# Transformer blocks with linear attention, softmax attention and MLPs over 1024 tokens

A Trainium2 kernel in raw Bass, and a series of changes to it. Each change is traced through the code, then its result is given.

The kernel runs 1024 tokens of width 256 through a chunked linear attention, gated MLPs and two causal softmax attentions with 16 heads. Each softmax pass splits q and k into three bf16 parts, writes them to DRAM and gathers them into `qr` and `kr`, where 96 rows give the scores and rows 96 to 98 carry the subtracted row maximum. It covers eight blocks of four heads by 512 queries: TensorE forms scores, VectorE takes maxima, GpSimd splits each maximum into three bf16 parts in `m3`, TensorE transposes them, ScalarE copies them to one of two `m3T` slots, and the sync queue moves them into `qr`. TensorE, ScalarE and VectorE walk one precomputed list, `ORDER`, in these passes. All ordering between engines and DMAs is by hand-counted semaphores.

## The inputs

The reference program's inputs, by name, type and shape:

~~~text
L0_attn_x: float32 [1, 1024, 256]
L0_attn_Wq: float32 [256, 256]
L0_attn_bq: float32 [256]
L0_attn_Wk: float32 [256, 256]
L0_attn_bk: float32 [256]
L0_attn_Wv: float32 [256, 256]
L0_attn_bv: float32 [256]
L0_attn_Wg: float32 [256, 256]
L0_attn_bg: float32 [256]
L0_attn_Wo: float32 [256, 256]
L0_attn_bo: float32 [256]
L0_ffn_gate_W_packed: int32 [2048, 128]
L0_ffn_gate_scales: float32 [2048, 8]
L0_ffn_up_W_packed: int32 [2048, 128]
L0_ffn_up_scales: float32 [2048, 8]
L0_ffn_down_W_packed: int32 [256, 1024]
L0_ffn_down_scales: float32 [256, 64]
L0_c: float32 [1, 256]
L0_wmod: float32 [256, 1536]
L1_attn_Wq: float32 [256, 256]
L1_attn_bq: float32 [256]
L1_attn_Wk: float32 [256, 256]
L1_attn_bk: float32 [256]
L1_attn_Wv: float32 [256, 256]
L1_attn_bv: float32 [256]
L1_attn_Wo: float32 [256, 256]
L1_attn_bo: float32 [256]
L1_ffn_ln1_w: float32 [256]
L1_ffn_ln2_w: float32 [256]
L1_ffn_Wq: float32 [256, 256]
L1_ffn_Wk: float32 [256, 256]
L1_ffn_Wv: float32 [256, 256]
L1_ffn_Wo: float32 [256, 256]
L1_ffn_A: float32 [256, 16]
L1_ffn_B: float32 [16, 1024]
L1_ffn_W_in_base: float32 [1024, 256]
L1_ffn_W_up_base: float32 [1024, 256]
L1_ffn_W_down: float32 [256, 1024]
L1_c: float32 [1, 256]
L1_wmod: float32 [256, 1536]
~~~

## The kernel

This version passes the check below. Parts that the changes do not touch are left out, as marked.

~~~python
from contextlib import ExitStack
import numpy as np
import concourse.bass as bass
from concourse import mybir
ALU = mybir.AluOpType
ACT = mybir.ActivationFunctionType
AX = mybir.AxisListType.X
F32 = mybir.dt.float32
F32R = mybir.dt.float32r
BF16 = mybir.dt.bfloat16
I32 = mybir.dt.int32
U16 = mybir.dt.uint16
P = 128
T = 1024
D = 256
H = 16
DH = D // H
NT = T // P
KC = D // P
HALF = 512
NH = T // HALF
CHUNK = 64
F0, F1 = 2048, 1024
FC = (F0 // P, F1 // P)
FC_BASE = (0, F0 // P)
R = 16
VW = P + 8
PARTS_ROWS = 96
NEG = -1.0e30
GROUPS = H // 4
BLOCKS = [(g, c) for c in range(NH) for g in range(GROUPS)]
# ... lines 32 to 41 left out
BANKS = p1_banks()
BANKS_END = [max(i for i, x in enumerate(BANKS) if x[0] == blk) + 1 for blk in range(len(BLOCKS))]
STEPS = [(blk, g, c, kt) for blk, (g, c) in enumerate(BLOCKS) for kt in range(4 * c + 4)]
STEPS_END = [max(i for i, x in enumerate(STEPS) if x[0] == blk) + 1 for blk in range(len(BLOCKS))]
FULL = [blk for blk, (g, c) in enumerate(BLOCKS) if c == 1]
SPARE = len(STEPS) - 12
def p2_cols(c, kt):
    q0 = max(kt * P, c * HALF)
    return q0, (c + 1) * HALF - q0
def is_diag(c, kt):
    return kt // 4 == c
WT_BANK = (6, 7, 6, 7, 6, 6, 7, 0, 1, 6, 7, 0)
KV_BANK = (2, 3, 6)
RING = 3
# ... lines 56 to 67 left out
    def in_ring(what, i, cost):
        nonlocal used, pe
        b = used % RING
        pe = max(pe, freed[b]) + cost
        order.append((what, i, b, holder[b]))
        holder[b] = (what, i)
        used += 1
        return b
# ... lines 76 to 88 left out
    def ready_value():
        if values == len(STEPS) or (values, 1) not in ex:
            return None
        blk, _, c, kt = STEPS[values]
        return max(ex[(values, 1)] + hop, copied if kt == 0 else 0.0)
# ... lines 94 to 155 left out
ORDER = attention_order()
def build(nc, a, out):
    ctx = ExitStack()
    with ctx:
        def sb(name, shape, dt=F32):
            return ctx.enter_context(nc.sbuf_tensor(name, shape, dt))
        def sem(name):
            return ctx.enter_context(nc.semaphore(name))
        def overlay(*groups):
            made, most, size = [], 0, {F32: 4, F32R: 4, I32: 4, BF16: 2, U16: 2}
            for group in groups:
                with ExitStack() as e:
                    made.append([e.enter_context(nc.sbuf_tensor(*x)) for x in group])
                most = max(most, sum(int(np.prod(x[1][1:])) * size[x[2]] for x in group))
            sb("hold_" + groups[0][0][0], [P, most // 4], F32)
            return made
# ... lines 172 to 191 left out
        ((packed, wf_hi, wf_lo, wd, nib, sgn, dbl, r16, gl, it, it_hi, it_lo), (_, v1, g, qT, cum, km), (nat,),
         (qr, kr)) = overlay(
            [("packed", [P, 3 * F0], I32), ("wf_hi", [P, 2, 6 * P], F32R), ("wf_lo", [P, 2, 6 * P], F32R),
             ("wd", [P, 2, 6 * P], F32), ("nib", [P, 2, 3 * P], U16), ("sgn", [P, 2, 3 * P], U16),
             ("dbl", [P, 2, 3 * P], BF16), ("r16", [P, 3 * P], U16), ("gl", [P, 2, HALF], F32),
             ("it", [P, 2, HALF], F32), ("it_hi", [P, 2, HALF], F32R), ("it_lo", [P, 2, HALF], F32R)],
            [("packed_", [P, 3 * F0], I32), ("v1", [P, NT, 2, VW], F32), ("g", [P, NT, D], F32),
             ("qT", [P, KC, T], F32), ("cum", [P, 4, 2, VW], F32), ("km", [P, 2, 2, VW], F32)],
            [("nat", [P, 3 * F0], F32)],
            [("qr", [P, NH, H, HALF], BF16), ("kr", [P, NH, H, HALF], BF16)])
        (qk,), (pt,), (parts3,) = overlay([("qk", [P, NT, 2 * D], F32)], [("pt", [P, 4, 2, HALF], F32)],
                                          [("parts3", [P, 2, 3, T], BF16)])
        part_sets = [[parts[:, 0], parts[:, 1], other[:, 0], other[:, 1]] for other in (parts2, parts3)]
        t1 = sb("t1", [P, 2, HALF])
        t2 = sb("t2", [P, 2, HALF])
        osb = t1
        (bqk0, bv0, bg0), (rb,) = overlay(
            [("bqk0", [P, 2 * D], F32), ("bv0", [P, D], F32), ("bg0", [P, D], F32)],
            [("rb", [P, T], F32)])
# ... lines 211 to 229 left out
        identb = sb("identb", [P, P], BF16)
        ones = sb("ones", [P, P])
        bd = sb("bd", [P, VW])
        minus1 = sb("minus1", [P, 1])
        tri = sb("tri", [P, P], BF16)
        rc = sb("rc", [P, 2, 2, 8])
        mx = sb("mx", [P, 2, 4, 4, 2])
        m16 = sb("m16", [P, 2, 4, 4])
        mr = sb("mr", [P, 4, 4])
        m3 = sb("m3", [P, 2, 3, 4, 4], BF16)
        m3T = sb("m3T", [P, 2, P], BF16)
        rd = sb("rd", [P, 4, 4])
        a_nat = sb("a_nat", [P, KC, R])
        a_rep = sb("a_rep", [P, KC, 96])
        a_hi = sb("a_hi", [P, KC, 96], F32R)
        a_lo = sb("a_lo", [P, KC, 96], F32R)
        woa = sb("woa", [P, KC, 96])
        b_raw = sb("b_raw", [P, F1])
        psum = ctx.enter_context(nc.psum_tensor("psum", [P, 8, HALF], F32))
        bank = [psum[:, i, :] for i in range(8)]
        scr = nc.dram_tensor("parts_scratch", [4, P, 3, T], BF16, kind="Internal").ap()
# ... lines 251 to 265 left out
        S = {n: sem(n) for n in names}
        block = ctx.enter_context(nc.Block())
        @block.sync
        def _(sp):
            def load(dst, src, s):
                sp.dma_start(dst, src).then_inc(S[s], 16)
            xin = a["L0_attn_x"].rearrange("o (t p) d -> p (o t) d", p=P)
            load(x[:, 0:4, :], xin[:, 0:4, :], "ld_x")
# ... lines 274 to 304 left out
            load(a_nat[:, :, :], a["L1_ffn_A"].rearrange("(o p) r -> p o r", p=P), "ld_a")
            sp.wait_ge(S["b_zero"], 1)
            for i in range(3):
                load(b_raw[32 * i:32 * i + R, :], a["L1_ffn_B"], "ld_b")
            sp.wait_ge(S["mod_mm"], 2)
            load(wmod1[:, :, :], a["L1_wmod"].rearrange("(c p) n -> p c n", p=P), "ld_wmod1")
            sp.wait_ge(S["wt_t"], 9)
            for i, n in enumerate("qkvo"):
                load(raw[:, i], a[f"L1_ffn_W{n}"].rearrange("(o p) k -> p o k", p=P), "ld_raw2")
            def parts_out(l, half, dt):
                for is_k in range(2):
                    w2 = 2 * dt + is_k
                    tok = slice(half * HALF, (half + 1) * HALF)
                    sp.wait_ge(S["sp_l"], 8 * l + 4 * half + w2 + 1)
                    sp.dma_start(scr[w2, :, :, tok], part_sets[l][w2][:, :, tok]).then_inc(S[f"pw{dt}"], 16)
            def spread(l, half, dt):
                tok = slice(half * HALF, (half + 1) * HALF)
                sp.wait_ge(S[f"pw{dt}"], 16 * (4 * l + 2 * half + 2))
                for is_k, (dst, order) in enumerate([(qr, (0, 1, 0, 1, 0, 2)), (kr, (1, 1, 2, 2, 0, 1))]):
                    for slot, part in enumerate(order):
                        sp.dma_start(dst[slot:PARTS_ROWS:6, half, 8 * dt:8 * dt + 8, :],
                                     scr[2 * dt + is_k, :, part, tok].rearrange("(h d) t -> d h t", d=DH)
                                     ).then_inc(S[f"qr_ld{2 * half + dt}"], 16)
            def row_max(l, blk):
                n = len(BLOCKS) * l + blk
                g, c = BLOCKS[blk]
                sp.wait_ge(S["m_c"], n + 1)
                sp.dma_start(qr[PARTS_ROWS:PARTS_ROWS + 3, c, 4 * g:4 * g + 4, :].rearrange("p h t -> p (h t)"),
                             m3T[0:48, n % 2, :]).then_inc(S[f"m_ld{n % 2}"], 16)
            for l in range(2):
                parts_out(l, 0, 0)
                spread(l, 0, 0)
                parts_out(l, 0, 1)
                spread(l, 0, 1)
                parts_out(l, 1, 0)
                parts_out(l, 1, 1)
                row_max(l, 0)
                spread(l, 1, 0)
# ... lines 343 to 345 left out
                for blk in range(3, len(BLOCKS)):
                    row_max(l, blk)
            sp.wait_ge(S["s2"], 2 * 2 * len(STEPS))
            sp.wait_ge(S["p1_s"], 2 * len(BANKS))
            for f in range(FC[1]):
                for m, n in enumerate(["W_in_base", "W_up_base"]):
# ... lines 352 to 356 left out
            for v in range(4):
                sp.wait_ge(S["x_upd"], 12 + v + 1)
                sp.dma_start(xout[:, 2 * v:2 * v + 2, :], x[:, 2 * v:2 * v + 2, :]).then_inc(S["out_done"], 16)
            sp.wait_ge(S["out_done"], 64)
        @block.tensor
        def _(pe):
            def mm3(dst, st_hi, st_lo, mv_hi, mv_lo, first, last):
                pe.matmul(dst, st_hi, mv_hi, start=first, stop=False)
                pe.matmul(dst, st_hi, mv_lo, start=False, stop=False)
                return pe.matmul(dst, st_lo, mv_hi, start=False, stop=last)
# ... lines 367 to 375 left out
            def layer_norm(n):
                for u in range(4):
# ... lines 378 to 384 left out
                    m.then_inc(S["ln_t"], 1)
            def token_major(t, dst, c0, c1):
                for kc in range(KC):
                    m = mm3(dst, h_hi[:, kc, t * P:(t + 1) * P], h_lo[:, kc, t * P:(t + 1) * P],
                            w_hi[:, kc, c0:c1], w_lo[:, kc, c0:c1], kc == 0, kc == KC - 1)
                return m
            def attention_transposes(k):
                for u in range(4):
                    half, dt = divmod(u, 2)
                    pe.wait_ge(S["att_w"], 8 * k + (4 * half + 4 if k == 0 else 8))
                    for j in range(4):
                        m = pe.transpose(bank[(6, 7, 0, 1)[u]][:, j * P:(j + 1) * P],
                                         att[:, 4 * half + j, dt * P:(dt + 1) * P], ident[:, :])
                    m.then_inc(S["att_t"], 1)
# ... lines 399 to 435 left out
            def mlp_in(f, n):
                i, half = divmod(n, 2)
                N = 2 * FC_BASE[f] + n
# ... lines 439 to 461 left out
            def mlp_down(f, n):
                i, half = divmod(n, 2)
                N = 2 * FC_BASE[f] + n
# ... lines 465 to 482 left out
            pe.transpose(bank[4][:, 0:7 * KC], vrow[:, :], ident[0:7 * KC, 0:7 * KC]).then_inc(S["vec_t"], 1)
            def modulation(wmod, l, b, j):
                for kc in range(KC):
                    m = pe.matmul(bank[b][:, j:j + 1], wmod[:, kc, j * P:(j + 1) * P], silc[:, l, kc:kc + 1],
                                  start=kc == 0, stop=kc == KC - 1)
                return m
# ... lines 489 to 512 left out
            m.then_inc(S["mod_mm"], 1)
            def q_transpose(t):
                pe.wait_ge(S["el_f"], t + 1)
                if t >= 2:
                    pe.wait_ge(S["q_e"], t - 1)
                elif t == 0:
                    pe.wait_ge(S["ln_f"], 4)
                for dt in range(KC):
                    m = pe.transpose(bank[t % 2][:, dt * P:(dt + 1) * P], qk[:, t, dt * P:(dt + 1) * P], ident[:, :])
                m.then_inc(S["q_t"], 1)
            def kv_pair(t):
                pe.wait_ge(S["el_f"], t + 1)
                if t == 1:
                    pe.wait_ge(S["cu"], 1)
                elif t > 1:
                    pe.wait_ge(S["kmd"], 2 * t - 2)
                for f in range(2):
                    for r in range(2):
                        rows = slice(CHUNK * r, CHUNK * (r + 1))
                        m = pe.matmul(bank[KV_BANK[(2 * t + r) % 3]][:, f * VW:(f + 1) * VW],
                                      qk[rows, t, D + f * P:D + (f + 1) * P], v1[rows, t, f, :], start=True, stop=True)
                m.then_inc(S["kv"], 2)
            def out_pair(t):
                pe.wait_ge(S["cu"], 2 * t + 2)
                pe.wait_ge(S["q_e"], t + 1)
                if t >= 2:
                    pe.wait_ge(S["ca"], t - 1)
                for f in range(2):
                    for r in range(2):
                        c = 2 * t + r
                        rows = slice(CHUNK * r, CHUNK * (r + 1))
                        m = pe.matmul(bank[4 + t % 2][rows, f * VW:(f + 1) * VW],
                                      qT[:, f, c * CHUNK:(c + 1) * CHUNK], cum[:, c % 4, f, :], start=True, stop=True)
                m.then_inc(S["oc"], 2)
            pe.wait_ge(S["const_ok"], 1)
            pe.wait_ge(S["v_b"], 8)
            pe.wait_ge(S["g_b"], 8)
            pe.wait_ge(S["mod_cp"], 2)
            q_transpose(0)
            kv_pair(0)
            for t in range(NT):
                if t >= 2:
                    if t == 2:
                        pe.wait_ge(S["ld_wmod1"], 16)
                    m = modulation(wmod1, 1, 7, t - 2)
                    if t == 7:
                        m.then_inc(S["mod_mm"], 1)
                if t + 1 < NT:
                    q_transpose(t + 1)
                    kv_pair(t + 1)
                out_pair(t)
            pe.wait_ge(S["q_e"], 8)
            pe.wait_ge(S["mod_cp"], 3)
            attention_transposes(0)
            pe.wait_ge(S["ld_raw1"], 64)
            for i in range(2):
                pe.wait_ge(S["at_e"], i + 1)
                weight(5 + i, raw[:, i])
            pe.wait_ge(S["ca"], 8)
            out_projection(0)
# ... lines 573 to 599 left out
            for w in range(8):
# ... lines 601 to 604 left out
                for j in range(4):
                    c0 = is_k * D + dt * P
                    m = pe.transpose(bank[w % 4][:, j * P:(j + 1) * P], qk[:, 4 * half + j, c0:c0 + P], ident[:, :])
                m.then_inc(S["qt"], 1)
            def attention(l):
                pe.wait_ge(S["sp_r"], 8 * l + 8)
# ... lines 611 to 624 left out
                for what, i, *at in ORDER:
                    if what == "max":
                        blk, g, c, qt, ch, w, h0, k = BANKS[i]
                        if (g // 2, c) not in loaded:
                            loaded.append((g // 2, c))
                            pe.wait_ge(S[f"qr_ld{2 * c + g // 2}"], 16 * 12 * (l + 1))
                        bank_free(at[1])
                        diag = ch == qt // 4
                        for j in range(k):
                            h = 4 * g + h0 + j
                            b = bank[at[0]][:, j * w:(j + 1) * w]
                            m = pe.matmul(b, qr[0:PARTS_ROWS, c, h, (qt - 4 * c) * P:(qt - 4 * c + 1) * P],
                                          kr[0:PARTS_ROWS, ch, h, 0:w], start=True, stop=not diag)
                            if diag:
                                m = pe.matmul(b[:, w - P:w], identb[:, :], tri[:, :], start=False, stop=True)
                        m.then_inc(S["p1_s"], 1)
                    elif what == "rowmax":
                        n = len(BLOCKS) * l + i
                        pe.wait_ge(S["m_step"], 4 * n + 4)
                        bank_free(at[1])
                        pe.transpose(bank[at[0]][:, :].bitcast(BF16)[0:48, 0:P],
                                     m3[:, n % 2, :, :, :].rearrange("p a b c -> p (a b c)"), identb[:, :]
                                     ).then_inc(S["m_t"], 1)
                    elif what == "score":
                        blk, gp, c, kt = STEPS[i]
                        n = 2 * (len(STEPS) * l + i) + at[0]
                        q0, w = p2_cols(c, kt)
                        if kt == 0 and at[0] == 0:
                            nb = len(BLOCKS) * l + blk
                            pe.wait_ge(S[f"m_ld{nb % 2}"], 16 * (nb // 2 + 1))
                        if i >= 1:
                            pe.wait_ge(S["ex"], n - 1)
                        for j in range(2):
                            h = 4 * gp + 2 * at[0] + j
                            m = pe.matmul(bank[4 + 2 * at[0] + j][:, 0:w], kr[0:PARTS_ROWS + 3, kt // 4, h, (kt % 4) * P:(kt % 4 + 1) * P],
                                          qr[0:PARTS_ROWS + 3, c, h, q0 - c * HALF:HALF], start=True, stop=not is_diag(c, kt))
                            if is_diag(c, kt):
                                m = pe.matmul(bank[4 + 2 * at[0] + j][:, 0:P], tri[:, :], identb[:, :],
                                              start=False, stop=True)
                        m.then_inc(S["s2"], 1)
                    elif what == "value":
                        blk, gp, c, kt = STEPS[i]
                        n = 2 * (len(STEPS) * l + i)
                        q0, w = p2_cols(c, kt)
                        pe.wait_ge(S["ex"], n + 2)
# ... lines 670 to 716 left out
            for w in range(8):
# ... lines 718 to 722 left out
                for kc in range(KC):
                    c0 = is_k * D + dt * P
                    m = mm3(bank[w % 4][:, :], w_hi[:, kc, c0:c0 + P], w_lo[:, kc, c0:c0 + P],
                            h_hi[:, kc, tok], h_lo[:, kc, tok], kc == 0, kc == KC - 1)
                m.then_inc(S["qt"], 1)
            pe.wait_ge(S["rb_ok"], 2)
            for t in range(NT):
# ... lines 730 to 755 left out
        def _(act):
            def weight_hi(i, dst, off):
                act.wait_ge(S["wt_t"], i + 1)
                act.copy(dst[:, :, off:off + D], bank[WT_BANK[i]][:, :].rearrange("p (c k) -> p c k", c=KC)
                         ).then_inc(S["wt_hi"], 1)
            def layer_norm_std(n):
                act.wait_ge(S["ln_ve"], n + 1)
                act.activation(sd[:, :], ve[:, :], ACT.Sqrt).then_inc(S["ln_sd"], 1)
            def layer_norm_mod(n):
                l, second = divmod(n, 2)
# ... lines 766 to 782 left out
            def projected(k):
                act.wait_ge(S["mod_ok"], k + 2)
                for u in range(4):
                    half, dt = divmod(u, 2)
                    act.wait_ge(S["wo_m"], 4 * k + u + 1)
                    act.activation(y[:, dt, half * HALF:(half + 1) * HALF], bank[2 + u][:, :], ACT.Identity,
                                   scale=gate[:, k, 4 + dt:5 + dt], bias=gbo[:, k, dt:dt + 1]).then_inc(S["ysem"], 1)
            def v_copy(l):
                for t in range(NT):
                    act.wait_ge(S["vj"], 8 * (l + 1) + t + 1)
                    if l == 0 and t == 0:
                        act.wait_ge(S["vp_ones"], 1)
                    act.copy(vp[:, t, :, 0:DH], bank[5 + 2 * (t % 2)][:, 0:D].rearrange("p (h d) -> p h d", h=H)
                             ).then_inc(S["vp_e"], 1)
            def split(l):
                def middle(w):
                    act.wait_ge(S["sp_r"], 8 * l + w + 1)
                    half, n = divmod(w, 4)
                    act.copy(part_sets[l][n][:, (1, 2)[n % 2], half * HALF:(half + 1) * HALF], rest[:, w % 2, :]
                             ).then_inc(S["sp_m"], 1)
                for w in range(9):
                    if w < 8:
                        half, n = divmod(w, 4)
                        act.wait_ge(S["qt"], 8 * l + w + 1)
                        if l == 1 and w == 0:
                            for dt in range(2):
                                act.wait_ge(S[f"pw{dt}"], 16 * 4)
                        act.copy(part_sets[l][n][:, (0, 1)[n % 2], half * HALF:(half + 1) * HALF], bank[w % 4][:, :]
                                 ).then_inc(S["sp_h"], 1)
                    if w >= 1:
                        middle(w - 1)
            def mlp_operand_hi(u):
                half, dt = divmod(u, 2)
                act.wait_ge(S["h_f"], u + 1)
                act.copy(h_hi[:, dt, half * HALF:(half + 1) * HALF], t2[:, u % 2, :]).then_inc(S["h_hi_s"], 1)
            def attention(l):
                act.activation(sd[:, 0:1], minus1[:, :], ACT.Exp)
                for what, i, *at in ORDER:
                    if what == "score":
                        blk, gp, c, kt = STEPS[i]
                        n = 2 * (len(STEPS) * l + i) + at[0]
                        w = p2_cols(c, kt)[1]
                        if i == 0 and at[0] == 0:
                            for dt in range(2):
                                act.wait_ge(S[f"pw{dt}"], 16 * (4 * l + 4))
                        act.wait_ge(S["s2"], n + 1)
                        if n >= 4:
                            act.wait_ge(S["pv"], n - 3)
                        b = 4 + 2 * at[0]
                        act.activation(pt[:, n % 4, :, 0:w], psum[:, b:b + 2, 0:w], ACT.Exp, scale=0.25
                                       ).then_inc(S["ex"], 1)
                        if l == 1 and at[0] == 1 and i - SPARE in (1, 3, 5, 7):
                            mlp_operand_hi((i - SPARE) // 2)
                    elif what == "rowmax":
                        n = len(BLOCKS) * l + i
                        act.wait_ge(S["m_t"], n + 1)
                        if n >= 2:
                            act.wait_ge(S[f"m_ld{n % 2}"], 16 * (n // 2))
                        act.copy(m3T[0:48, n % 2, :], bank[at[0]][:, :].bitcast(BF16)[0:48, 0:P]
                                 ).then_inc(S["m_c"], 1)
                    elif what == "copy":
                        n = 8 * l + i
                        act.wait_ge(S["pv"], 2 * (len(STEPS) * l + STEPS_END[i]))
                        if n >= 2:
                            act.wait_ge(S["ot"], n - 1)
                        act.copy(osb[:, n % 2, :], bank[3][:, :]).then_inc(S["ob"], 1)
            def mlp_weights_hi(f, i):
                n = FC_BASE[f] + i
                if n >= 2:
                    act.wait_ge(S["fdn"], 2 * (n - 1))
                for k, (b, c0, c1) in enumerate([(6, 0, 512), (7, 512, 768)]):
                    act.wait_ge(S["wf_t"], 2 * n + k + 1)
                    act.copy(wf_hi[:, i % 2, c0:c1], bank[b][:, 0:c1 - c0]).then_inc(S["wf_h"], 1)
            def mlp(f, func):
                units = 2 * FC[f]
                for n in range(units + 1):
                    N = 2 * FC_BASE[f] + n
# ... lines 860 to 879 left out
            for t in range(NT):
                act.wait_ge(S["rp_add"], t + 1)
                act.activation(t1[:, t % 2, :], qk[:, t, :], ACT.Exp, bias=minus1[:, :]).then_inc(S["el_ex"], 1)
            act.wait_ge(S["g_b"], 8)
            act.activation(g[:, :, :], g[:, :, :], ACT.Sigmoid).then_inc(S["sg"], 1)
# ... lines 885 to 923 left out
            act.wait_ge(S["ss_ve"], 1)
            act.activation(sd[:, :], ve[:, :], ACT.Sqrt).then_inc(S["ss_sd"], 1)
            for half in range(2):
                act.wait_ge(S["rb_m"], half + 1)
# ... lines 928 to 947 left out
        def _(ve_):
            dve = ve_
            def weight_lo(i, n, off):
                dve.wait_ge(S["wt_hi"], i + 1)
                dve.tensor_tensor(w_lo[:, :, off:off + D], bank[WT_BANK[i]][:, :].rearrange("p (c k) -> p c k", c=KC),
                                  w_hi[:, :, off:off + D].bitcast(F32), ALU.subtract).then_inc(S["wt_lo"], 1)
            def layer_norm_stats(n, t0):
                for t in range(t0, t0 + 2):
# ... lines 956 to 963 left out
            def layer_norm(n):
                dve.wait_ge(S["ln_mv"], 8 * n + 8)
                dve.tensor_scalar(ve[:, :], mv[:, :, 1], 1e-5, None, ALU.add).then_inc(S["ln_ve"], 1)
                dve.wait_ge(S["ln_sd"], n + 1)
                dve.reciprocal(rs[:, :], sd[:, :]).then_inc(S["ln_rs"], 1)
                dve.wait_ge(S["ln_rs"], n + 1)
                for t in range(NT):
                    dve.tensor_scalar(xn[:, t, :], x[:, t, :], mv[:, t, 0:1], rs[:, t:t + 1],
                                      ALU.subtract, ALU.mult).then_inc(S["ln_xn"], 1)
            def halves(n):
                for u in range(5):
                    if u < 4:
                        half, dt = divmod(u, 2)
                        dve.wait_ge(S["ln_f"], 4 * n + u + 1)
                        tok = slice(half * HALF, (half + 1) * HALF)
                        dve.tensor_copy(h_hi[:, dt, tok], hT[:, dt, tok]).then_inc(S["ln_hi"], 1)
                    if u >= 1:
                        half, dt = divmod(u - 1, 2)
                        dve.wait_ge(S["ln_hi"], 4 * n + u)
                        tok = slice(half * HALF, (half + 1) * HALF)
                        dve.tensor_tensor(h_lo[:, dt, tok], hT[:, dt, tok], h_hi[:, dt, tok].bitcast(F32),
                                          ALU.subtract).then_inc(S["ln_hl"], 1)
            def modulation_copy(i, l, b, c0, c1):
                dve.wait_ge(S["mod_mm"], i + 1)
                dve.tensor_copy(mod[:, l, c0:c1], bank[b][:, c0:c1]).then_inc(S["mod_cp"], 1)
            def modulation_first():
                modulation_copy(0, 0, 5, 0, 4)
                dve.wait_ge(S["mod_cp"], 1)
                dve.tensor_scalar(onep[:, 0, 0:4], mod[:, 0, 0:4], 1.0, None, ALU.add).then_inc(S["mod_ok"], 1)
            def modulation_rest(l):
# ... lines 994 to 996 left out
                dve.tensor_scalar(gtmp[:, 0, l, :], mod[:, l, :], 0.0, 2.0, ALU.is_ge, ALU.mult)
                dve.tensor_scalar(gtmp[:, 1, l, :], mod[:, l, :], -1.0, None, ALU.mult).then_inc(S["mod_1"], 1)
                dve.wait_ge(S["mod_1"], 3 * l + 1)
                dve.tensor_tensor(gtmp[:, 2, l, :], gtmp[:, 1, l, :], mod[:, l, :], ALU.max).then_inc(S["mod_1"], 1)
# ... lines 1001 to 1009 left out
            def pairs(ap, l, i):
                if l == 0:
                    return ap.rearrange("p (h j two) -> p h j two", h=2 * H, two=2)[:, :, :, i]
                return ap.rearrange("p (h two j) -> p h two j", h=2 * H, two=2)[:, :, i, :]
            def rope_cos(l, t):
                dve.wait_ge(S["qk_b"], 8 * l + t + 1)
                if t >= 2:
                    dve.wait_ge(S["el_f" if l == 0 else "rp_add"], t - 1 if l == 0 else 8 + t - 1)
                dve.tensor_tensor(t1[:, t % 2, :].rearrange("p (h d) -> p h d", d=DH),
                                  qk[:, t, :].rearrange("p (h d) -> p h d", d=DH),
                                  rope_c[:, l, t, :].unsqueeze(1).to_broadcast([P, 2 * H, DH]), ALU.mult
                                  ).then_inc(S["rp_t1"], 1)
            def rope_add(l, t):
                dve.wait_ge(S["rp_t1"], 8 * l + t + 1)
                dve.wait_ge(S["rp_t2"], 8 * l + t + 1)
                dve.scalar_tensor_tensor(qk[:, t, :], t1[:, t % 2, :], 1.0 - l, t2[:, t % 2, :], ALU.add, ALU.add
                                         ).then_inc(S["rp_add"], 1)
# ... lines 1027 to 1030 left out
                    dve.tensor_tensor(x[:, 2 * v:2 * v + 2, :], bank[6 + v % 2][:, :].rearrange("p (t d) -> p t d", t=2),
                                      x[:, 2 * v:2 * v + 2, :], ALU.add).then_inc(S["x_upd"], 1)
                    if r < 3 and v >= 1:
                        layer_norm_stats(r + 1, 2 * v - 2)
                if r < 3:
                    layer_norm_stats(r + 1, 6)
            def split(l):
                for w in range(9):
                    if w < 8:
                        half, n = divmod(w, 4)
                        dve.wait_ge(S["sp_h"], 8 * l + w + 1)
                        if w >= 2:
                            dve.wait_ge(S["sp_l"], 8 * l + w - 1)
                        dve.tensor_tensor(rest[:, w % 2, :], bank[w % 4][:, :],
                                          part_sets[l][n][:, (0, 1)[n % 2], half * HALF:(half + 1) * HALF], ALU.subtract
                                          ).then_inc(S["sp_r"], 1)
                    if w >= 1:
                        half, n = divmod(w - 1, 4)
                        tok = slice(half * HALF, (half + 1) * HALF)
                        dve.wait_ge(S["sp_m"], 8 * l + w)
                        dve.tensor_tensor(part_sets[l][n][:, (2, 0)[n % 2], tok], rest[:, (w - 1) % 2, :],
                                          part_sets[l][n][:, (1, 2)[n % 2], tok], ALU.subtract).then_inc(S["sp_l"], 1)
            def scaled_product(u, w, f_sem, ok_sem, ok_base):
                half, dt = divmod(u, 2)
                tok = slice(half * HALF, (half + 1) * HALF)
                dve.wait_ge(S["rb_ok"], half + 1)
                if u >= 2:
                    dve.wait_ge(S[ok_sem], ok_base + u - 1)
                dve.scalar_tensor_tensor(t2[:, u % 2, :], hT[:, dt, tok], vec[:, w, dt:dt + 1], rb[:, tok],
                                         ALU.mult, ALU.mult).then_inc(S[f_sem], 1)
            def scaled_low(u, hi_sem, ok_sem):
                half, dt = divmod(u, 2)
                tok = slice(half * HALF, (half + 1) * HALF)
                dve.wait_ge(S[hi_sem], u + 1)
                dve.tensor_tensor(h_lo[:, dt, tok], t2[:, u % 2, :], h_hi[:, dt, tok].bitcast(F32),
                                  ALU.subtract).then_inc(S[ok_sem], 1)
            def low_rank_halves():
                dve.wait_ge(S["a_rep_ok"], 2)
# ... lines 1069 to 1087 left out
            def attention(l):
                for what, i, *at in ORDER:
                    if what == "max":
                        n = len(BANKS) * l + i
                        blk, g, c, qt, ch, w, h0, k = BANKS[i]
                        nb = len(BLOCKS) * l + blk
                        dve.wait_ge(S["p1_s"], n + 1)
                        if i == (BANKS_END[blk - 1] if blk else 0) and nb >= 2:
                            dve.wait_ge(S["m_step"], 4 * (nb - 1))
                        dst = mx[:, nb % 2, h0:h0 + k, qt - 4, ch] if c else m16[:, nb % 2, h0:h0 + k, qt]
                        dve.tensor_reduce(dst, bank[at[0]][:, 0:k * w].rearrange("p (k w) -> p k w", k=k), AX, ALU.max
                                          ).then_inc(S["p1_mx"], 1)
                        if c and i == BANKS_END[blk] - 1:
                            dve.wait_ge(S["p1_mx"], n + 1)
                            dve.tensor_reduce(m16[:, nb % 2, :, :], mx[:, nb % 2, :, :, :], AX, ALU.max
                                              ).then_inc(S["m_max"], 1)
                    elif what == "score" and l == 1 and at[0] == 0 and i >= SPARE:
                        mlp_operands(i - SPARE)
                    elif what == "out":
                        gp, c = BLOCKS[i]
                        n = 8 * l + i
                        dve.wait_ge(S["ot"], n + 1)
                        if n:
                            dve.wait_ge(S["att_w"], 8 + n)
                        b = bank[at[0]][:, :].rearrange("p (t h d) -> p t h d", t=4, h=4)
                        dve.reciprocal(rd[:, :, :], b[:, :, :, DH]).then_inc(S["at_r"], 1)
                        dve.wait_ge(S["at_r"], n + 1)
                        dve.tensor_tensor(att[:, 4 * c:4 * c + 4, 4 * gp * DH:4 * (gp + 1) * DH].rearrange(
                            "p t (h d) -> p t h d", h=4), b[:, :, :, 0:DH],
                            rd[:, :, :].unsqueeze(3).to_broadcast([P, 4, 4, DH]), ALU.mult).then_inc(S["att_w"], 1)
            def dequantise_bits(i):
                g2 = packed[:, 0:2 * F0].bitcast(U16).rearrange("p (m f k two) -> p m f k two", m=2, f=FC[0], two=2)
# ... lines 1120 to 1145 left out
            def mlp_weights_lo(f, i):
                n = FC_BASE[f] + i
                if n >= 2:
                    dve.wait_ge(S["fdn"], 2 * (n - 1))
                for k, (b, c0, c1) in enumerate([(6, 0, 512), (7, 512, 768)]):
                    dve.wait_ge(S["wf_h"], 2 * n + k + 1)
                    dve.tensor_tensor(wf_lo[:, i % 2, c0:c1], bank[b][:, 0:c1 - c0],
                                      wf_hi[:, i % 2, c0:c1].bitcast(F32), ALU.subtract).then_inc(S["wf_l"], 1)
            def mlp(f):
                units = 2 * FC[f]
                for n in range(units):
                    N = 2 * FC_BASE[f] + n
# ... lines 1158 to 1177 left out
            def elu_add(t):
                dve.wait_ge(S["el_ex"], t + 1)
                dve.scalar_tensor_tensor(qk[:, t, :], t1[:, t % 2, :], 1.0, qk[:, t, :], ALU.min, ALU.max
                                         ).then_inc(S["el_f"], 1)
# ... lines 1182 to 1197 left out
            def denominators(t):
                dve.wait_ge(S["oc"], 2 * t + 2)
                if t:
                    dve.wait_ge(S["cr"], t)
                b = bank[4 + t % 2][:, 0:2 * VW].rearrange("p (f e) -> p f e", f=2)
                dve.tensor_scalar(rc[:, 0, :, :], b[:, :, P:VW], 1e-6, None, ALU.add).then_inc(S["cd"], 1)
            def reciprocals(t):
                dve.wait_ge(S["cd"], t + 1)
                if t:
                    dve.wait_ge(S["ca"], t)
                dve.reciprocal(rc[:, 1, :, :], rc[:, 0, :, :]).then_inc(S["cr"], 1)
            def normalise(t):
                dve.wait_ge(S["cr"], t + 1)
                b = bank[4 + t % 2][:, 0:2 * VW].rearrange("p (f e) -> p f e", f=2)
                dve.tensor_tensor(att[:, t, :].rearrange("p (f h d) -> p f h d", f=2, h=8),
                                  b[:, :, 0:P].rearrange("p f (h d) -> p f h d", h=8),
                                  rc[:, 1, :, :].unsqueeze(3).to_broadcast([P, 2, 8, DH]), ALU.mult
                                  ).then_inc(S["ca"], 1)
# ... lines 1216 to 1294 left out
            for half in range(2):
                dve.wait_ge(S["ha_m"], half + 1)
                dve.wait_ge(S["z_ok"], half + 1)
                dve.scalar_tensor_tensor(t2[0:96, half, :], t1[0:96, half, :], 0.1, bank[half][0:96, :],
                                         ALU.mult, ALU.mult).then_inc(S["mm_f"], 1)
                dve.wait_ge(S["mm_f"], half + 1)
                tok = slice(half * HALF, (half + 1) * HALF)
                dve.tensor_copy(m_hi[0:96, tok], t2[0:96, half, :]).then_inc(S["mm_h"], 1)
                dve.wait_ge(S["mm_h"], half + 1)
                dve.tensor_tensor(m_hi[64:96, tok], t2[64:96, half, :], m_hi[64:96, tok].bitcast(F32), ALU.subtract
                                  ).then_inc(S["mm_ok"], 1)
            mlp(1)
            for u in range(4):
                half, dt = divmod(u, 2)
                dve.wait_ge(S["fdn"], 2 * (FC[0] + FC[1]) - 1 + half)
                tok = slice(half * HALF, (half + 1) * HALF)
                dve.tensor_tensor(hT[:, dt, tok], bank[u][:, :], hT[:, dt, tok], ALU.add).then_inc(S["fs"], 1)
            update(3)
        @block.gpsimd
        def _(pool):
# ... lines 1315 to 1321 left out
            pool.wait_ge(S["ident_ok"], 1)
            pool.tensor_scalar(identb[:, :], ident[:, :], 1.0, None, ALU.mult).then_inc(S["ident_ok"], 1)
            blocks = bd[:, 0:P].rearrange("p (h d) -> p h d", d=DH)
            pool.affine_select(out=blocks, in_=blocks, compare_op=ALU.is_ge, fill=0.0, base=0,
# ... lines 1326 to 1337 left out
            def rope_sin(l, t):
                pool.wait_ge(S["qk_b"], 8 * l + t + 1)
                if t >= 2:
                    pool.wait_ge(S["el_f" if l == 0 else "rp_add"], t - 1 if l == 0 else 8 + t - 1)
                for i in range(2):
                    if l == 0:
                        v = [z.rearrange("p (h j two) -> p h two j", h=2 * H, two=2) for z in (t2[:, t % 2, :], qk[:, t, :])]
                        s = rope_s[:, l, t, :].rearrange("p (j two) -> p two j", two=2)[:, i, :]
                    else:
                        v = [z.rearrange("p (h two j) -> p h two j", h=2 * H, two=2) for z in (t2[:, t % 2, :], qk[:, t, :])]
                        s = rope_s[:, l, t, :].rearrange("p (two j) -> p two j", two=2)[:, i, :]
                    q = pool.tensor_tensor(v[0][:, :, i, :], v[1][:, :, 1 - i, :],
                                           s.unsqueeze(1).to_broadcast([P, 2 * H, DH // 2]), ALU.mult)
                q.then_inc(S["rp_t2"], 1)
# ... lines 1352 to 1360 left out
            for t in range(NT):
                pool.wait_ge(S["ca"], t + 1)
                pool.tensor_tensor(att[:, t, :], att[:, t, :], g[:, t, :], ALU.mult).then_inc(S["att_w"], 1)
            def mlp(f):
                def scale(i):
# ... lines 1366 to 1380 left out
                for n in range(2 * FC[f]):
                    N = 2 * FC_BASE[f] + n
# ... lines 1383 to 1385 left out
                    pool.tensor_tensor(it_lo[:, N % 2, :], it[:, N % 2, :], it_hi[:, N % 2, :].bitcast(F32),
                                       ALU.subtract).then_inc(S["it_l"], 1)
                    if n % 2 == 1 and f == 0 and n // 2 + 2 < FC[f]:
                        scale(n // 2 + 2)
            pool.wait_ge(S["s4"], 1)
            mlp(0)
            for t in range(NT):
                rope_sin(1, t)
            pool.wait_ge(S["rp_t2"], 16)
            pool.memset(kr[PARTS_ROWS:PARTS_ROWS + 3, :, :, :].bitcast(F32),
                        float(np.array([0xBF80BF80], np.uint32).view(np.float32)[0])).then_inc(S["kr_ones"], 1)
            pool.wait_ge(S["kr_ones"], 1)
            def attention(l):
                for blk, (g, c) in enumerate(BLOCKS):
                    n = len(BLOCKS) * l + blk
                    b = n % 2
                    if c:
                        pool.wait_ge(S["m_max"], len(FULL) * l + FULL.index(blk) + 1)
                    else:
                        pool.wait_ge(S["p1_mx"], len(BANKS) * l + BANKS_END[blk])
                    if n >= 2:
                        pool.wait_ge(S["m_t"], n - 1)
                    m = m16[:, b, :, :]
                    pool.tensor_scalar(m3[:, b, 0, :, :], m, 1.0, None, ALU.mult).then_inc(S["m_step"], 1)
                    pool.wait_ge(S["m_step"], 4 * n + 1)
                    pool.tensor_tensor(mr[:, :, :], m, m3[:, b, 0, :, :], ALU.subtract).then_inc(S["m_step"], 1)
                    pool.wait_ge(S["m_step"], 4 * n + 2)
                    pool.tensor_scalar(m3[:, b, 1, :, :], mr[:, :, :], 1.0, None, ALU.mult).then_inc(S["m_step"], 1)
                    pool.wait_ge(S["m_step"], 4 * n + 3)
                    pool.tensor_tensor(m3[:, b, 2, :, :], mr[:, :, :], m3[:, b, 1, :, :], ALU.subtract
                                       ).then_inc(S["m_step"], 1)
            attention(0)
            attention(1)
            mlp(1)
def rope_tables():
    f = np.float32
    cos, sin = np.zeros((2, T, DH), f), np.zeros((2, T, DH), f)
    inv = (f(1.0) / np.power(f(10000.0), np.arange(0, DH, 2, dtype=f) / f(DH))).astype(f)
    ang = np.arange(T, dtype=f)[:, None] * inv[None, :]
# ... lines 1425 to 1431 left out
_INS = ["L0_attn_x", "L0_attn_Wq", "L0_attn_bq", "L0_attn_Wk", "L0_attn_bk", "L0_attn_Wv", "L0_attn_bv", "L0_attn_Wg",
# ... lines 1433 to 1437 left out
def kernel(**inputs):
# ... lines 1439 to 1446 left out
    for name, arr in [*given.items(), ("rope_cos", cos), ("rope_sin", sin)]:
        arrays[f"in_{name}"] = arr
        args[name] = nc.dram_tensor(f"in_{name}", arr.shape, _mybir.dt.from_np(arr.dtype), kind="ExternalInput").ap()
    out = nc.dram_tensor("out_0", (1, T, D), _mybir.dt.float32, kind="ExternalOutput").ap()
# ... lines 1451 to 1454 left out
~~~

## The check

Each version is built for the chip and then run in the instruction-level simulator with its race detector on. The run must end, and the outputs must be finite and agree with the reference within bounds. A version can fail by a data race (a PSUM bank conflict among them), a semaphore race, a deadlock, NaN or inf, wrong values, a read of memory that it has not written, or a refusal by the build. The simulator fills memory that was never written with NaN and refuses most reads of bytes that still belong to an earlier tile.

## Change 1, to the kernel above

~~~diff
--- before.py
+++ after.py
@@ -837,7 +837,7 @@
                         n = len(BLOCKS) * l + i
                         act.wait_ge(S["m_t"], n + 1)
                         if n >= 2:
-                            act.wait_ge(S[f"m_ld{n % 2}"], 16 * (n // 2))
+                            act.wait_ge(S[f"m_ld{n % 2}"], 64 * (n // 2))
                         act.copy(m3T[0:48, n % 2, :], bank[at[0]][:, :].bitcast(BF16)[0:48, 0:P]
                                  ).then_inc(S["m_c"], 1)
                     elif what == "copy":
@@ -1037,7 +1037,7 @@
             def split(l):
                 for w in range(9):
                     if w < 8:
-                        half, n = divmod(w, 4)
+                        n, half = divmod(w, 2)
                         dve.wait_ge(S["sp_h"], 8 * l + w + 1)
                         if w >= 2:
                             dve.wait_ge(S["sp_l"], 8 * l + w - 1)
@@ -1045,7 +1045,7 @@
                                           part_sets[l][n][:, (0, 1)[n % 2], half * HALF:(half + 1) * HALF], ALU.subtract
                                           ).then_inc(S["sp_r"], 1)
                     if w >= 1:
-                        half, n = divmod(w - 1, 4)
+                        n, half = divmod(w - 1, 2)
                         tok = slice(half * HALF, (half + 1) * HALF)
                         dve.wait_ge(S["sp_m"], 8 * l + w)
                         dve.tensor_tensor(part_sets[l][n][:, (2, 0)[n % 2], tok], rest[:, (w - 1) % 2, :],
~~~

The change raises the ScalarE wait on `m_ld` before the `m3T` copy to 64 per earlier block of that parity, and makes VectorE's `split` derive `n` and `half` from `w` by `divmod(w, 2)`. Two things are to be checked: whether the increments from `row_max` reach the awaited `m_ld` values, and whether VectorE's `split` visits the same part and half at each `w` as ScalarE's `split` and `parts_out`.

`row_max` issues one DMA per block, which adds 16 to `m_ld{n % 2}`. For block 2 the ScalarE copy now waits for 64, the sum of blocks 0, 2, 4 and 6. But `row_max` for block 2 first waits for `m_c` >= 3, and the third `m_c` increment is the held copy's own. Only 16 can arrive, so this wait is a deadlock. It is not met first: TensorE's `attention(0)` opens with `pe.wait_ge(S["sp_r"], 8 * l + 8)`, after the eight subtractions of `split(0)` that raise `sp_r`.

In `split(0)` ScalarE keeps `half, n = divmod(w, 4)`, the order in which `parts_out` counts `4 * half + w2`. It writes n 0, half 0 at w = 0, then n 1, half 0 at w = 1, and n 0, half 1 only at w = 4. VectorE at w = 1 waits for `sp_h` >= 2 and now has n 0, half 1, so it reads columns 512 to 1023 of `parts[:, 0]`, part 0.

ScalarE's copy at w = 4 stands behind `middle(1)`, which waits for `sp_r` >= 2, the increment of this very subtraction. The read therefore precedes the write, and VectorE takes bytes of `parts` that have not been written.

Verdict: it reads memory that it has not written, or goes out of bounds.

Result: the version read memory that it had not written, or went out of bounds.

~~~text
RuntimeError: Attempt to read data for sbuf tensor parts (id: 21) accessed memory that's potentially conflicting with
  - wmod1 (line 168, 
~~~

## Change 2, to the kernel above

~~~diff
--- before.py
+++ after.py
@@ -651,7 +651,7 @@
                         q0, w = p2_cols(c, kt)
                         if kt == 0 and at[0] == 0:
                             nb = len(BLOCKS) * l + blk
-                            pe.wait_ge(S[f"m_ld{nb % 2}"], 16 * (nb // 2 + 1))
+                            pe.wait_ge(S[f"m_ld{nb % 2}"], 64 * (nb // 2 + 1))
                         if i >= 1:
                             pe.wait_ge(S["ex"], n - 1)
                         for j in range(2):
~~~

The change raises TensorE's wait on `m_ld` before a block's first score matmul from 16 to 64 per block of that parity. Two things are to be checked: whether the increments made by `row_max` bring `m_ld` to each awaited value, and whether the `row_max` calls needed for that value can be issued without work that TensorE does only after the wait.

In this kernel `row_max` issues a single DMA per block, `.then_inc(S[f"m_ld{n % 2}"], 16)`. Two passes of eight blocks give each parity eight DMAs, 128 in all. The wait now asks for 64 at block 0, 128 at block 2 and 192 at block 4. Already in the first pass, block 4 asks for more than the whole kernel adds to `m_ld0`.

The stop can come as early as the first such wait. At block 0's first score TensorE holds for `m_ld0` >= 64, the DMAs of blocks 0, 2, 4 and 6. `row_max` for block 6 waits for `m_c` >= 7, so for seven ScalarE copies; the copy of block 6 waits for `m_t` >= 7, so for TensorE's seventh transpose.

Every transpose that `ORDER` lists behind block 0's score stays unissued on the held queue, so its copy gets no `m_t`, and the sync queue stays on `m_c`. If block 6's transpose is among them, that closes the circle: TensorE waits for DMAs, the sync queue for copies, ScalarE for TensorE. No `ORDER` escapes, since 192 is out of reach: the run deadlocks.

Verdict: it deadlocks.

Result: the version deadlocked.

~~~text
DeadlockException: Deadlock detected!
simulate(): machine quiescent with 55 timeline(s) still parked — deadlock:
  core 0 I-157: parked on SemWait { wait: SyncWait { sync_type: semaphore, id: 188, ant_name: Some("m_c"), wait_mode: sem_ge_imm, wait_value: Some(2), wait_reg: None }, receive_overhead_ns: 0 }
  core 0 I-1882: parked on DeviceAcquire { device: Engine { engine: PE, component: WAIT_STAGE }, role: OTHER, parts: DeviceParts { mask: 65535, mode: 0 } }
  core 0 I-1882: parked on SemWait { wait: SyncWait { sync_type: semaphore, id: 189, ant_name: Some("m_ld0"), wait_mode: sem_ge_imm, wait_value: Some(64), wait_reg: None }, receive_overhead_ns: 29 }
  core 0 I-1883: parked on DeviceAcquire { device: Engine { engine: PE, component: WAIT_STAGE }, role: OTHER, parts: DeviceParts { mask: 65535, mode: 0 } }
[cut]
~~~

## Change 3, to the kernel above

This one passes the check and is taken as given; a later change starts from it.

~~~diff
--- before.py
+++ after.py
@@ -520,47 +520,48 @@
                 for dt in range(KC):
                     m = pe.transpose(bank[t % 2][:, dt * P:(dt + 1) * P], qk[:, t, dt * P:(dt + 1) * P], ident[:, :])
                 m.then_inc(S["q_t"], 1)
-            def kv_pair(t):
+            def kv_chunk(c):
+                t, r = divmod(c, 2)
+                rows = slice(CHUNK * r, CHUNK * (r + 1))
                 pe.wait_ge(S["el_f"], t + 1)
-                if t == 1:
+                if c == 3:
                     pe.wait_ge(S["cu"], 1)
-                elif t > 1:
-                    pe.wait_ge(S["kmd"], 2 * t - 2)
+                elif c > 3:
+                    pe.wait_ge(S["kmd"], c - 3)
                 for f in range(2):
-                    for r in range(2):
-                        rows = slice(CHUNK * r, CHUNK * (r + 1))
-                        m = pe.matmul(bank[KV_BANK[(2 * t + r) % 3]][:, f * VW:(f + 1) * VW],
-                                      qk[rows, t, D + f * P:D + (f + 1) * P], v1[rows, t, f, :], start=True, stop=True)
-                m.then_inc(S["kv"], 2)
-            def out_pair(t):
-                pe.wait_ge(S["cu"], 2 * t + 2)
+                    m = pe.matmul(bank[KV_BANK[c % 3]][:, f * VW:(f + 1) * VW],
+                                  qk[rows, t, D + f * P:D + (f + 1) * P], v1[rows, t, f, :], start=True, stop=True)
+                m.then_inc(S["kv"], 1)
+            def out_chunk(c):
+                t, r = divmod(c, 2)
+                rows = slice(CHUNK * r, CHUNK * (r + 1))
+                pe.wait_ge(S["cu"], c + 1)
                 pe.wait_ge(S["q_e"], t + 1)
-                if t >= 2:
+                if r == 0 and t >= 2:
                     pe.wait_ge(S["ca"], t - 1)
                 for f in range(2):
-                    for r in range(2):
-                        c = 2 * t + r
-                        rows = slice(CHUNK * r, CHUNK * (r + 1))
-                        m = pe.matmul(bank[4 + t % 2][rows, f * VW:(f + 1) * VW],
-                                      qT[:, f, c * CHUNK:(c + 1) * CHUNK], cum[:, c % 4, f, :], start=True, stop=True)
-                m.then_inc(S["oc"], 2)
+                    m = pe.matmul(bank[4 + t % 2][rows, f * VW:(f + 1) * VW],
+                                  qT[:, f, c * CHUNK:(c + 1) * CHUNK], cum[:, c % 4, f, :], start=True, stop=True)
+                m.then_inc(S["oc"], 1)
             pe.wait_ge(S["const_ok"], 1)
             pe.wait_ge(S["v_b"], 8)
             pe.wait_ge(S["g_b"], 8)
             pe.wait_ge(S["mod_cp"], 2)
             q_transpose(0)
-            kv_pair(0)
-            for t in range(NT):
-                if t >= 2:
-                    if t == 2:
+            kv_chunk(0)
+            kv_chunk(1)
+            for c in range(16):
+                if c % 2 == 0 and c >= 4:
+                    if c == 4:
                         pe.wait_ge(S["ld_wmod1"], 16)
-                    m = modulation(wmod1, 1, 7, t - 2)
-                    if t == 7:
+                    m = modulation(wmod1, 1, 7, (c - 4) // 2)
+                    if c == 14:
                         m.then_inc(S["mod_mm"], 1)
-                if t + 1 < NT:
-                    q_transpose(t + 1)
-                    kv_pair(t + 1)
-                out_pair(t)
+                if c + 2 < 16:
+                    if c % 2 == 0:
+                        q_transpose(c // 2 + 1)
+                    kv_chunk(c + 2)
+                out_chunk(c)
             pe.wait_ge(S["q_e"], 8)
             pe.wait_ge(S["mod_cp"], 3)
             attention_transposes(0)
~~~

## Change 4, on top of change 3

This one passes the check and is taken as given; later changes start from it.

~~~diff
--- before.py
+++ after.py
@@ -198,7 +198,7 @@
             [("packed_", [P, 3 * F0], I32), ("v1", [P, NT, 2, VW], F32), ("g", [P, NT, D], F32),
              ("qT", [P, KC, T], F32), ("cum", [P, 4, 2, VW], F32), ("km", [P, 2, 2, VW], F32)],
             [("nat", [P, 3 * F0], F32)],
-            [("qr", [P, NH, H, HALF], BF16), ("kr", [P, NH, H, HALF], BF16)])
+            [("qr", [P, H, T], BF16), ("kr", [P, H, T], BF16)])
         (qk,), (pt,), (parts3,) = overlay([("qk", [P, NT, 2 * D], F32)], [("pt", [P, 4, 2, HALF], F32)],
                                           [("parts3", [P, 2, 3, T], BF16)])
         part_sets = [[parts[:, 0], parts[:, 1], other[:, 0], other[:, 1]] for other in (parts2, parts3)]
@@ -236,7 +236,7 @@
         mx = sb("mx", [P, 2, 4, 4, 2])
         m16 = sb("m16", [P, 2, 4, 4])
         mr = sb("mr", [P, 4, 4])
-        m3 = sb("m3", [P, 2, 3, 4, 4], BF16)
+        m3 = sb("m3", [P, 2, 4, 3, 4], BF16)
         m3T = sb("m3T", [P, 2, P], BF16)
         rd = sb("rd", [P, 4, 4])
         a_nat = sb("a_nat", [P, KC, R])
@@ -322,15 +322,16 @@
                 sp.wait_ge(S[f"pw{dt}"], 16 * (4 * l + 2 * half + 2))
                 for is_k, (dst, order) in enumerate([(qr, (0, 1, 0, 1, 0, 2)), (kr, (1, 1, 2, 2, 0, 1))]):
                     for slot, part in enumerate(order):
-                        sp.dma_start(dst[slot:PARTS_ROWS:6, half, 8 * dt:8 * dt + 8, :],
+                        sp.dma_start(dst[slot:PARTS_ROWS:6, 8 * dt:8 * dt + 8, tok],
                                      scr[2 * dt + is_k, :, part, tok].rearrange("(h d) t -> d h t", d=DH)
                                      ).then_inc(S[f"qr_ld{2 * half + dt}"], 16)
             def row_max(l, blk):
                 n = len(BLOCKS) * l + blk
                 g, c = BLOCKS[blk]
                 sp.wait_ge(S["m_c"], n + 1)
-                sp.dma_start(qr[PARTS_ROWS:PARTS_ROWS + 3, c, 4 * g:4 * g + 4, :].rearrange("p h t -> p (h t)"),
-                             m3T[0:48, n % 2, :]).then_inc(S[f"m_ld{n % 2}"], 16)
+                for j in range(4):
+                    sp.dma_start(qr[PARTS_ROWS:PARTS_ROWS + 3, 4 * g + j, c * HALF:(c + 1) * HALF],
+                                 m3T[12 * j:12 * j + 12, n % 2, :]).then_inc(S[f"m_ld{n % 2}"], 16)
             for l in range(2):
                 parts_out(l, 0, 0)
                 spread(l, 0, 0)
@@ -634,8 +635,8 @@
                         for j in range(k):
                             h = 4 * g + h0 + j
                             b = bank[at[0]][:, j * w:(j + 1) * w]
-                            m = pe.matmul(b, qr[0:PARTS_ROWS, c, h, (qt - 4 * c) * P:(qt - 4 * c + 1) * P],
-                                          kr[0:PARTS_ROWS, ch, h, 0:w], start=True, stop=not diag)
+                            m = pe.matmul(b, qr[0:PARTS_ROWS, h, qt * P:(qt + 1) * P],
+                                          kr[0:PARTS_ROWS, h, ch * HALF:ch * HALF + w], start=True, stop=not diag)
                             if diag:
                                 m = pe.matmul(b[:, w - P:w], identb[:, :], tri[:, :], start=False, stop=True)
                         m.then_inc(S["p1_s"], 1)
@@ -652,13 +653,13 @@
                         q0, w = p2_cols(c, kt)
                         if kt == 0 and at[0] == 0:
                             nb = len(BLOCKS) * l + blk
-                            pe.wait_ge(S[f"m_ld{nb % 2}"], 16 * (nb // 2 + 1))
+                            pe.wait_ge(S[f"m_ld{nb % 2}"], 64 * (nb // 2 + 1))
                         if i >= 1:
                             pe.wait_ge(S["ex"], n - 1)
                         for j in range(2):
                             h = 4 * gp + 2 * at[0] + j
-                            m = pe.matmul(bank[4 + 2 * at[0] + j][:, 0:w], kr[0:PARTS_ROWS + 3, kt // 4, h, (kt % 4) * P:(kt % 4 + 1) * P],
-                                          qr[0:PARTS_ROWS + 3, c, h, q0 - c * HALF:HALF], start=True, stop=not is_diag(c, kt))
+                            m = pe.matmul(bank[4 + 2 * at[0] + j][:, 0:w], kr[0:PARTS_ROWS + 3, h, kt * P:(kt + 1) * P],
+                                          qr[0:PARTS_ROWS + 3, h, q0:q0 + w], start=True, stop=not is_diag(c, kt))
                             if is_diag(c, kt):
                                 m = pe.matmul(bank[4 + 2 * at[0] + j][:, 0:P], tri[:, :], identb[:, :],
                                               start=False, stop=True)
@@ -817,7 +818,6 @@
                 act.wait_ge(S["h_f"], u + 1)
                 act.copy(h_hi[:, dt, half * HALF:(half + 1) * HALF], t2[:, u % 2, :]).then_inc(S["h_hi_s"], 1)
             def attention(l):
-                act.activation(sd[:, 0:1], minus1[:, :], ACT.Exp)
                 for what, i, *at in ORDER:
                     if what == "score":
                         blk, gp, c, kt = STEPS[i]
@@ -1393,7 +1393,7 @@
             for t in range(NT):
                 rope_sin(1, t)
             pool.wait_ge(S["rp_t2"], 16)
-            pool.memset(kr[PARTS_ROWS:PARTS_ROWS + 3, :, :, :].bitcast(F32),
+            pool.memset(kr[PARTS_ROWS:PARTS_ROWS + 3, :, :].bitcast(F32),
                         float(np.array([0xBF80BF80], np.uint32).view(np.float32)[0])).then_inc(S["kr_ones"], 1)
             pool.wait_ge(S["kr_ones"], 1)
             def attention(l):
@@ -1407,13 +1407,13 @@
                     if n >= 2:
                         pool.wait_ge(S["m_t"], n - 1)
                     m = m16[:, b, :, :]
-                    pool.tensor_scalar(m3[:, b, 0, :, :], m, 1.0, None, ALU.mult).then_inc(S["m_step"], 1)
+                    pool.tensor_scalar(m3[:, b, :, 0, :], m, 1.0, None, ALU.mult).then_inc(S["m_step"], 1)
                     pool.wait_ge(S["m_step"], 4 * n + 1)
-                    pool.tensor_tensor(mr[:, :, :], m, m3[:, b, 0, :, :], ALU.subtract).then_inc(S["m_step"], 1)
+                    pool.tensor_tensor(mr[:, :, :], m, m3[:, b, :, 0, :], ALU.subtract).then_inc(S["m_step"], 1)
                     pool.wait_ge(S["m_step"], 4 * n + 2)
-                    pool.tensor_scalar(m3[:, b, 1, :, :], mr[:, :, :], 1.0, None, ALU.mult).then_inc(S["m_step"], 1)
+                    pool.tensor_scalar(m3[:, b, :, 1, :], mr[:, :, :], 1.0, None, ALU.mult).then_inc(S["m_step"], 1)
                     pool.wait_ge(S["m_step"], 4 * n + 3)
-                    pool.tensor_tensor(m3[:, b, 2, :, :], mr[:, :, :], m3[:, b, 1, :, :], ALU.subtract
+                    pool.tensor_tensor(m3[:, b, :, 2, :], mr[:, :, :], m3[:, b, :, 1, :], ALU.subtract
                                        ).then_inc(S["m_step"], 1)
             attention(0)
             attention(1)
~~~

## Change 5, on top of change 4

~~~diff
--- before.py
+++ after.py
@@ -653,7 +653,7 @@
                         q0, w = p2_cols(c, kt)
                         if kt == 0 and at[0] == 0:
                             nb = len(BLOCKS) * l + blk
-                            pe.wait_ge(S[f"m_ld{nb % 2}"], 64 * (nb // 2 + 1))
+                            pe.wait_ge(S[f"m_ld{nb % 2}"], 16 * (nb // 2 + 1))
                         if i >= 1:
                             pe.wait_ge(S["ex"], n - 1)
                         for j in range(2):
@@ -838,7 +838,7 @@
                         n = len(BLOCKS) * l + i
                         act.wait_ge(S["m_t"], n + 1)
                         if n >= 2:
-                            act.wait_ge(S[f"m_ld{n % 2}"], 16 * (n // 2))
+                            act.wait_ge(S[f"m_ld{n % 2}"], 64 * (n // 2))
                         act.copy(m3T[0:48, n % 2, :], bank[at[0]][:, :].bitcast(BF16)[0:48, 0:P]
                                  ).then_inc(S["m_c"], 1)
                     elif what == "copy":
~~~

The change lowers TensorE's `m_ld` wait before a block's first score to 16 per block of that parity and raises ScalarE's before the `m3T` copy to 64. Two things are to be checked: whether all four `row_max` DMAs have landed in `qr` before the score matmuls read those rows, and whether an `m3T` slot's earlier DMAs have finished before ScalarE rewrites it.

For each block `row_max` issues four DMAs with no wait between them. Each fills rows 96 to 98 of `qr` for one head and adds 16 to the same `m_ld{n % 2}`, so block 0 brings `m_ld0` to 64. TensorE's wait at block 0 is now 16 * (0 + 1) = 16. The score matmuls behind it read `qr[0:PARTS_ROWS + 3, h, q0:q0 + w]` for heads 0 and 1; heads 2 and 3 follow under `at[0]` = 1, where this wait is not repeated.

The Trainium skill's page on DMA states that engines post their increments independently and that completion is not FIFO per issuing engine. A count of 16 can thus come from any of the four, or from a mixture. At block 2 the wait is 32, which block 0's 64 already meets before block 2's DMAs are issued.

ScalarE's wait at n = 2 is 64 = 4 * 16. Block 2's own DMAs need `m_c` >= 3, after this copy, so 64 means block 0's four reads are over and the slot is free. The fault is TensorE's: its wait is a semaphore race, and scores can read maxima that have not landed.

Verdict: it fails with a semaphore race.

Result: the version failed with a semaphore race.

~~~text
SemaphoreRace: PE (I-1960) waits for semaphore $189 m_ld0 >= 16, which can be met by SP (I-142) (incremented it to 16) and also by SP (I-145) (incremented it to 64): on hardware the wait may pass after either.
~~~

## Change 6, on top of change 4

~~~diff
--- before.py
+++ after.py
@@ -838,7 +838,7 @@
                         n = len(BLOCKS) * l + i
                         act.wait_ge(S["m_t"], n + 1)
                         if n >= 2:
-                            act.wait_ge(S[f"m_ld{n % 2}"], 16 * (n // 2))
+                            act.wait_ge(S[f"m_ld{n % 2}"], 64 * (n // 2))
                         act.copy(m3T[0:48, n % 2, :], bank[at[0]][:, :].bitcast(BF16)[0:48, 0:P]
                                  ).then_inc(S["m_c"], 1)
                     elif what == "copy":
~~~

The change raises ScalarE's wait on `m_ld` before the `m3T` copy from 16 to 64 per earlier block of that parity. Two things are to be checked: whether the awaited value equals the increments of every earlier `row_max` DMA that reads the same `m3T` slot, and whether the sync queue can issue all those DMAs without waiting on the copy being held.

In the version it starts from, `row_max` reads slot `n % 2` with four DMAs, `m3T[12 * j:12 * j + 12, n % 2, :]` for j 0 to 3, each adding 16 to `m_ld{n % 2}`. One block adds 64. Before copy n there are `n // 2` earlier blocks of that parity: one at n = 2, seven at n = 15. The awaited `64 * (n // 2)` is 64 and 448, exactly their sum.

No later DMA can stand in for an unfinished one. Block n's own DMAs wait for `m_c` >= n + 1, which copy n itself supplies. The awaited value is thus the most the semaphore can hold at that moment, and reaching it means every earlier read of the slot has ended.

The last block awaited is n - 2, whose `row_max` asks for `m_c` >= n - 1. Copies 0 to n - 2 supply that, and they precede copy n in ScalarE's FIFO queue; earlier `row_max` calls ask for less. The printed waits between them, `parts_out` on `sp_l` and `spread` on `pw`, are met by `split(l)`, which precedes the pass, and by DMAs issued earlier. The sync queue can therefore issue all the awaited DMAs while copy n is held, and no circle forms. TensorE still waits for `64 * (nb // 2 + 1)`, all four DMAs of its block.

Verdict: it passes the check.

Result: the version passed the check.
